# A change to a kernel

A Trainium2 kernel in raw Bass. Each change is traced through the code before it is run; then its result is given, and at the end why.

## The inputs

From the reference program:

~~~python
kernel_name = 'mk_decoder_preln_d1_seqx_r4_9ad3fe'
~~~

The reference program's inputs, by name, type and shape:

~~~text
x: float32 [16, 128, 256]
ctx_1024: float32 [16, 128, 256]
L0_attn_latent_w: float32 [256, 72]
L0_attn_latent_b: float32 [72]
L0_attn_Wd_w: float32 [16, 256, 72]
L0_attn_Wd_b: float32 [16, 72]
L0_attn_out_w: float32 [1152, 256]
L0_attn_out_b: float32 [256]
L0_xattn_w: float32 [1, 1, 256]
L0_xattn_u: float32 [1, 1, 256]
L0_ffn_router_w: float32 [8, 256]
L0_ffn_w_gate: float32 [8, 512, 256]
L0_ffn_w_up: float32 [8, 512, 256]
L0_ffn_w_down: float32 [8, 256, 512]
~~~

## The kernel

This version passes the check below. Parts that the changes do not touch are left out, as marked.

~~~python
import numpy as np
import concourse.bass as bass
from concourse import mybir
from contextlib import ExitStack
B, T, C = 16, 128, 256
H, L = 16, 72
NE, F = 8, 512
GB = 4
NG = B // GB
NU = NG * 16
EPS = 1e-5
class Queue:
    def __init__(self, sem):
        self.sem, self.count, self.ops, self.met = sem, 0, [], {}
    def add(self, make, *waits, sig=True):
        need = {}
        for w in waits:
            if w is None:
                continue
            s, v = w
            need[id(s)] = (s, max(v, need.get(id(s), (s, 0))[1]))
        for s, v in need.values():
            if self.met.get(id(s), 0) < v:
                self.met[id(s)] = v
                self.ops.append(("wait", s, v))
        if sig:
            self.count += 1
        self.ops.append(("do", make, self.sem if sig else None))
        return (self.sem, self.count)
    def dma(self, make, sem, total, *waits):
        self.add(make, *waits, sig=False)
        self.ops[-1] = ("dma", make, sem)
        return (sem, total)
    def play(self, eng):
        for kind, a, b in self.ops:
            if kind == "wait":
                eng.wait_ge(a, b)
            elif kind == "dma":
                a(eng).then_inc(b, 16)
            else:
                i = a(eng)
                if b is not None:
                    i.then_inc(b, 1)
def build(nc, x, ctxin, lw, lb, wd, wdb, ow, ob, xw, xu, rw, wf, out):
# ... lines 45 to 47 left out
    ALU = mybir.AluOpType
    ACT = mybir.ActivationFunctionType
    AX = mybir.AxisListType
    ctx = ExitStack()
    with ctx:
        def sb(name, shape, dt=fp32, stack=ctx):
            return stack.enter_context(nc.sbuf_tensor(name, shape, dt))
        def sem(name):
            return ctx.enter_context(nc.semaphore(name))
        PE, DVE, SC, PL = (Queue(sem(n)) for n in ("s_pe", "s_dve", "s_act", "s_pool"))
        SP = Queue(sem("s_sp"))
        X = sb("X", [128, B, C])
        XN = sb("XN", [128, GB, C])
        EX = sb("EX", [128, GB, C])
# ... lines 62 to 68 left out
        LG = sb("LG", [128, B, NE])
        DW = sb("DW", [128, B, NE])
        with ExitStack() as s0:
            raw = sb("raw", [L, H * C], fp32, s0)
        with ExitStack() as s0:
            sb("pad24", [128, 6144], fp32, s0)
            cxa = sb("cxa", [128, 2048], fp32, s0)
        CX = cxa[:, 0:1024].rearrange("p (b c) -> p b c", b=GB)
        XT2 = [sb(f"XT2_{g}", [128, 2, 2, 512], f32r) for g in range(NG)]
        s1 = ExitStack()
        xnT = sb("xnT", [128, 2, 2, 512], f32r, s1)
        KT = [sb(f"KT{i}", [L, 2, 512], f32r, s1) for i in range(2)]
        V = [sb(f"V{i}", [128, 2, GB, L], f32r, s1) for i in range(2)]
        Vf = sb("Vf", [128, GB, L], fp32, s1)
        qT = [sb(f"qT{i}", [L, 2, 4, 512], f32r, s1) for i in range(2)]
        Wd = sb("Wd", [128, 2, 2, H, L], f32r, s1)
        Ow = sb("Ow", [L, 2, H, C], f32r, s1)
        Lw = sb("Lw", [128, 2, 2, L], f32r, s1)
        obr = sb("obr", [1, 2, C], f32r, s1)
        onr = sb("onr", [1, 128], f32r, s1)
        EB = [sb(f"EB{i}", [128, 4, 128], fp32, s1) for i in range(2)]
        PT = sb("PT", [128, 2, 512], f32r, s1)
        ZT = sb("ZT", [L, 2, 512], f32r, s1)
        maskr = sb("maskr", [128, 4, 128], f32r, s1)
        identr = sb("identr", [128, 128], f32r, s1)
        s1.close()
        WF = [sb(f"WF{i}", [128, 2, 3072], f32r) for i in range(2)]
        SG = [sb(f"SG{i}", [128, 512]) for i in range(2)]
        HF = [sb(f"HF{i}", [128, 512]) for i in range(2)]
        HR = [sb(f"HR{i}", [128, 2, 512], f32r) for i in range(3)]
        P = [ctx.enter_context(nc.psum_tensor(f"P{i}", [128, 512], fp32)) for i in range(6)]
        PO = ctx.enter_context(nc.psum_tensor("PO", [128, 2, 512], fp32))
        QB, SB, PTB, YB, TR = P[0], [P[1], P[2]], P[3], P[4], P[5]
        off = [0]
        def piece(n):
            off[0] += n
            return small[:, off[0] - n:off[0]]
        mv1 = piece(32).rearrange("p (b s) -> p b s", s=2)
        st = piece(24).rearrange("p (b s) -> p b s", s=6)
        rs1 = piece(16)
        ve = piece(16)
        tt = piece(16)
        mv2 = piece(8).rearrange("p (b s) -> p b s", s=2)
        rs2 = piece(4)
        nr = piece(4)
        mr = piece(4)
        NM = [piece(4) for _ in range(2)]
        SM = [piece(4) for _ in range(2)]
# ... lines 117 to 135 left out
        x_in = []
# ... lines 137 to 139 left out
        def load_x(g):
            x_in.append(SP.dma(lambda e: e.dma_start(X[:, GB * g:GB * g + GB, :], xv[:, GB * g:GB * g + GB, :]), s_x[g], 16))
        load_x(0)
        n_small = 0
        for dst, src in ((lbc[0:L, :], lb.rearrange("(l a) -> l a", a=1)),
                         (lbb, lb.rearrange("(a l) -> a l", a=1).broadcast_to([128, L])),
                         (wdb_s[0:L, :], wdb), (xws, xw), (xus, xu), (rwf, rw),
                         (obf[0:1, :], ob.rearrange("(a c) -> a c", a=1)), (rLw, lw)):
# ... lines 148 to 164 left out
        def rsqrt(v, y, n, *waits):
            t = DVE.add(lambda e: e.tensor_scalar(y.bitcast(i32), v.bitcast(i32), -0.5, 1597463007.0, ALU.mult, ALU.add), *waits)
            for _ in range(3):
                t = DVE.add(lambda e: e.tensor_tensor(tt[:, 0:n], y, y, ALU.mult), t)
                t = DVE.add(lambda e: e.scalar_tensor_tensor(out=tt[:, 0:n], in0=tt[:, 0:n], scalar=-0.5, in1=v, op0=ALU.mult, op1=ALU.mult), t)
                t = DVE.add(lambda e: e.scalar_tensor_tensor(out=y, in0=tt[:, 0:n], scalar=1.5, in1=y, op0=ALU.add, op1=ALU.mult), t)
            return t
        def stats(b0, mv, y, *waits):
            ts = [DVE.add(lambda e, b=b: e.bn_stats(st[:, b, :], X[:, b0 + b, :]), *waits) for b in range(GB)]
            for b in range(GB):
                t = DVE.add(lambda e, b=b: e.bn_aggr(mv[:, b, :], st[:, b, :]), ts[b])
            t = DVE.add(lambda e: e.tensor_scalar(ve[:, 0:GB], mv[:, :, 1], EPS, None, ALU.add), t)
            return rsqrt(ve[:, 0:GB], y, GB, t)
        def split(hi, lo, src, *waits):
            a = SC.add(lambda e: e.activation(hi, src, ACT.Copy), *waits)
            return a, DVE.add(lambda e: e.tensor_tensor(lo, src, hi.bitcast(fp32), ALU.subtract), a)
        def split_bias(hi, lo, src, bias, *waits):
            a = SC.add(lambda e: e.activation(hi, src, ACT.Identity, bias=bias), *waits)
            return a, DVE.add(lambda e: e.scalar_tensor_tensor(out=lo, in0=src, scalar=bias, in1=hi.bitcast(fp32),
                                                               op0=ALU.add, op1=ALU.subtract), a)
        def mm3(o, lt, rt_, start, stop, *waits, skip=False):
            for n, (a, b) in enumerate(((0, 0), (0, 1), (1, 0))):
                r = PE.add(lambda e, a=a, b=b, s=start and n == 0, z=stop and n == 2:
                           e.matmul(o, lt(a), rt_(b), start=s, stop=z, skip_group_check=skip),
                           *(waits if n == 0 else ()), sig=stop and n == 2)
            return r
        state = {"tr": [None, None], "xn": None}
        def tr_free():
            return state["tr"]
# ... lines 194 to 201 left out
        def d0_fill():
            d = []
            for k in range(2):
                d.append(PL.add(lambda e, k=k: e.tensor_scalar(D0[:, k, :], arena[:, 0:517], ew[:, k:k + 1], None, ALU.add), ew_ok, zero_ok))
            t = None
            for k in range(2):
                t = PL.add(lambda e, k=k: e.memset(D0[:, k, 0:517:129], 0.0), d[k])
            return t
        ln1 = {}
        last_q = {}
        kv = {}
        def ln1_stats(g):
            t = stats(GB * g, mv1[:, GB * g:GB * g + GB, :], rs1[:, GB * g:GB * g + GB], x_in[g])
            ln1[g] = t
        def transposed(dst, w_free):
            done = []
            for k in range(2):
                for b in range(GB):
                    p = PE.add(lambda e, b=b, k=k: e.transpose(TR[:, 128 * b:128 * b + 128], XN[:, b, 128 * k:128 * k + 128], ident[:, :]),
                               state["xn"], ident_ok, *tr_free(), sig=b == GB - 1)
                r = split(dst[:, 0, k, :], dst[:, 1, k, :], TR[:, :], p, w_free)
                state["tr"] = list(r)
                done += r
            state["xn_free"] = p
            return done
        state["xn_free"] = on_ok
        def normalise(b0, mv, y, *waits):
            for b in range(GB):
                t = PL.add(lambda e, b=b: e.tensor_scalar(XN[:, b, :], X[:, b0 + b, :], mv[:, b, 0:1], y[:, b:b + 1],
                                                          ALU.subtract, ALU.mult), state["xn_free"], *waits)
            state["xn"] = t
        def stage_a(g):
            normalise(GB * g, mv1[:, GB * g:GB * g + GB, :], rs1[:, GB * g:GB * g + GB], ln1[g])
            xt = transposed(xnT, last_q.get(g - 1))
            i = g % 2
            old = kv_free.get(g - 2, ())
            for k in range(2):
                p = mm3(QB[0:L, :], lambda a, k=k: Lw[:, a, k, :], lambda a, k=k: xnT[:, a, k, :], k == 0, k == 1,
                        *xt, *lw_ok, *state.get("qb", ()))
            kt = split_bias(KT[i][:, 0, :], KT[i][:, 1, :], QB[0:L, :], lbc[0:L, :], p, *old)
            state["qb"] = kt
            for b in range(GB):
                for k in range(2):
                    p = mm3(TR[:, L * b:L * b + L], lambda a, k=k, b=b: xnT[:, a, k, 128 * b:128 * b + 128],
                            lambda a, k=k: Lw[:, a, k, :], k == 0, k == 1, *tr_free())
            bb = lbb.unsqueeze(1).broadcast_to([128, GB, L])
            t = DVE.add(lambda e: e.tensor_tensor(Vf[:, :, :], TR[:, 0:GB * L].rearrange("p (b l) -> p b l", b=GB), bb, ALU.add),
                        p, small_in, state.get("vf_free"))
            state["tr"] = [t, None]
            v = split(V[i][:, 0], V[i][:, 1], Vf[:, :, :], t, *old)
            state["vf_free"] = v[1]
            kv[g] = (kt, v)
        kv_free = {}
        q_ok = {}
        s_read = {}
        def q_head(hg, j):
            g, h, i = hg // 4, 4 * (hg % 4) + j, hg % 2
            for k in range(2):
                p = mm3(QB[0:L, :], lambda a, k=k: Wd[:, a, k, h, :], lambda a, k=k: xnT[:, a, k, :], k == 0, k == 1,
                        *(wd_ok if k == 0 else ()), *state["qb"])
            last_q[g] = p
            r = split_bias(qT[i][:, 0, j, :], qT[i][:, 1, j, :], QB[0:L, :], wdb_s[0:L, h:h + 1], p, wdb_ok, s_read.get(4 * (hg - 2) + 3))
            state["qb"] = r
            q_ok.setdefault(hg, []).extend(r)
        ep, ev, FA, FB, FC = (arena[:, 518 * i:518 * i + 517] for i in range(5))
# ... lines 267 to 273 left out
        def fwd(a):
            return a[:, 0:516].rearrange("p (b j) -> p b j", j=129)[:, :, 0:128]
        def bwd(a):
            return a[:, 1:517].rearrange("p (b j) -> p b j", j=129)[:, :, 1:129]
        def stage_w(g, k):
            cin = ctx_in[g]
            tv = TR[:, :].rearrange("p (b j) -> p b j", j=128)
            for b in range(GB):
                p = PE.add(lambda e, b=b: e.transpose(TR[:, 128 * b:128 * b + 128], CX[:, b, 128 * k:128 * k + 128], ident[:, :]),
                           cin, ident_ok, *tr_free(), sig=b == GB - 1)
            state["cx_free"] = p
            a1 = SC.add(lambda e: e.activation(epv, tv, ACT.Exp), p, zero_ok, *ar["f"])
            a2 = SC.add(lambda e: e.activation(cuv, tv, ACT.Exp, bias=xus[:, k:k + 1]), small_in)
            d1 = DVE.add(lambda e: e.tensor_tensor(evv, tv, epv, ALU.mult), a1, a2)
            d2 = DVE.add(lambda e: e.tensor_tensor(cwv, tv, cuv, ALU.mult), a2)
            state["tr"] = [d2, a2]
            f1 = DVE.add(lambda e: e.tensor_tensor_scan(FA, D0[:, k, :], ep, 0.0, ALU.mult, ALU.add), d0_ok, a1, *ar["f"])
            f2 = DVE.add(lambda e: e.tensor_tensor_scan(FB[:, ::-1], D0[:, k, ::-1], ep[:, ::-1], 0.0, ALU.mult, ALU.add))
            g1 = DVE.add(lambda e: e.tensor_tensor_scan(FC, D0[:, k, :], ev, 0.0, ALU.mult, ALU.add), d1)
            p1 = PL.add(lambda e: e.tensor_tensor(cuv, cuv, fwd(FA), ALU.add), f1, a2, d2)
            p2 = PL.add(lambda e: e.tensor_tensor(cuv, cuv, bwd(FB), ALU.add), f2, p1)
            g2 = DVE.add(lambda e: e.tensor_tensor_scan(FA[:, ::-1], D0[:, k, ::-1], ev[:, ::-1], 0.0, ALU.mult, ALU.add), p1)
            p3 = PL.add(lambda e: e.tensor_tensor(cwv, cwv, fwd(FC), ALU.add), g1, d2)
            p4 = PL.add(lambda e: e.tensor_tensor(cwv, cwv, bwd(FA), ALU.add), g2, p3)
            last = []
            for key, src, dst, ok in (("d", cuv, WKd, p2), ("n", cwv, WKn, p4)):
                for b in range(GB):
                    p = PE.add(lambda e, b=b, src=src: e.transpose(TR[:, 128 * b:128 * b + 128], src[:, b, :], ident[:, :]),
                               ok, *tr_free(), sig=b == GB - 1)
                last.append(p)
                a = SC.add(lambda e, dst=dst: e.activation(dst[:, :, 128 * k:128 * k + 128], tv, ACT.Copy), p, wk_free[key])
                state["tr"] = [a, None]
                wk_ok[key] = a
            ar["f"] = (last[0], last[1], g2, p4)
            state["cx_free"] = last[1]
            if k == 1 and g + 1 < NG:
                ctx_in.append(SP.dma(lambda e: e.dma_start(CX, cv[:, GB * (g + 1):GB * (g + 2), :]), s_c, 16 * (g + 2),
                                     state["cx_free"]))
        exp_ok, p_ok, pt_ok, y_done, z_ok, o_done, t_done = {}, {}, {}, {}, {}, {}, {}
        def unit(n):
            return n // 16, (n % 16) // 4, n % 4
        def stage_s(n):
            g, hq, b = unit(n)
            i, S = (n // 4) % 2, SB[n % 2]
            k = KT[g % 2]
            p = PE.add(lambda e: e.matmul(S[:, :], identr[:, :], maskr[:, :, :].rearrange("p a b -> p (a b)"), start=True, stop=False,
                                          skip_group_check=True), idr_ok, mask_ok, exp_ok.get(n - 2), sig=False)
            for j in range(4):
                p = mm3(S[:, 128 * j:128 * j + 128], lambda a, j=j: qT[i][:, a, j, 128 * b:128 * b + 128],
                        lambda a: k[:, a, 128 * b:128 * b + 128], False, True, *(q_ok[n // 4] + list(kv[g][0]) if j == 0 else ()), skip=True)
            s_read[n] = p
            Sv = S[:, :].rearrange("p (h s) -> p h s", h=4)
            d = DVE.add(lambda e: e.tensor_reduce(NM[n % 2], Sv, AX.X, ALU.max, negate=True), p, exp_ok.get(n - 2))
            for j in range(4):
                a = SC.add(lambda e, j=j: e.activation(EB[n % 2][:, j, :], S[:, 128 * j:128 * j + 128], ACT.Exp, bias=NM[n % 2][:, j:j + 1],
                                                       accum_out=SM[n % 2][:, j:j + 1]), d, t_done.get(n - 2), p_ok.get(n - 2))
            exp_ok[n] = a
            d = DVE.add(lambda e: e.reciprocal(SM[n % 2], SM[n % 2]), a)
            p_ok[n] = PL.add(lambda e: e.tensor_tensor(EB[n % 2][:, :, :], EB[n % 2][:, :, :],
                                                       SM[n % 2].unsqueeze(2).broadcast_to([128, 4, 128]), ALU.mult), d)
        def stage_t(n):
            for j in range(4):
                p = PE.add(lambda e, j=j: e.transpose(PTB[:, 128 * j:128 * j + 128], EB[n % 2][:, j, :], ident[:, :]),
                           p_ok[n], ident_ok, *pt_ok.get(n - 1, ()), sig=j == 3)
            t_done[n] = p
            pt_ok[n] = split(PT[:, 0, :], PT[:, 1, :], PTB[:, :], p, y_done.get(n - 1))
        def stage_y(n):
            g, hq, b = unit(n)
            v = V[g % 2]
            y_done[n] = mm3(YB[0:L, :], lambda a: v[:, a, b, :], lambda a: PT[:, a, :], True, True,
                            *pt_ok[n], *kv[g][1], *z_ok.get(n - 1, ()))
            kv_free[g] = (s_read[n], y_done[n])
            z_ok[n] = split(ZT[:, 0, :], ZT[:, 1, :], YB[0:L, :], y_done[n], o_done.get(n - 1))
        def stage_o(n):
            g, hq, b = unit(n)
            o = PO[:, b // 2, 256 * (b % 2):256 * (b % 2) + 256]
            if hq == 0:
                for a in range(2):
                    PE.add(lambda e, a=a: e.matmul(o, onr[:, :], obr[:, a, :], start=a == 0 and b % 2 == 0, stop=False, skip_group_check=True),
                           on_ok, *ob_ok, state.get("o_free"), sig=False)
            for j in range(4):
                h = 4 * hq + j
                p = mm3(o, lambda a, j=j: ZT[:, a, 128 * j:128 * j + 128], lambda a, h=h: Ow[:, a, h, :], False, j == 3,
                        *z_ok[n], *ow_ok, skip=True)
            o_done[n] = p
        ev_ = {}
        def e_add(g):
            v = X[:, GB * g:GB * g + GB, :]
            t = DVE.add(lambda e: e.tensor_tensor(v, PO[:, :, :].rearrange("p a (b c) -> p (a b) c", b=2), v, ALU.add),
                        o_done[16 * g + 15], state["xn"])
            state["o_free"] = t
            ev_["x1"] = t
        def e_ln2(g):
            t = stats(GB * g, mv2, rs2, ev_["x1"], ev_.get("nr_free"))
            a = DVE.add(lambda e: e.tensor_scalar(nr, rs2, -1.0, None, ALU.mult), t)
            ev_["nr"] = DVE.add(lambda e: e.tensor_tensor(mr, mv2[:, :, 0], rs2, ALU.mult), t)
        def e_sig(g):
            for b in range(GB):
                a = SC.add(lambda e, b=b: e.activation(EX[:, b, :], X[:, GB * g + b, :], ACT.Exp, bias=mr[:, b:b + 1], scale=nr[:, b:b + 1]),
                           ev_["nr"], mask_ok, ev_.get("x2"))
            ev_["nr_free"] = a
            ev_["d"] = DVE.add(lambda e: e.scalar_tensor_tensor(out=EX[:, :, :].rearrange("p b c -> p (b c)"),
                                                                in0=EX[:, :, :].rearrange("p b c -> p (b c)"), scalar=1.0,
                                                                in1=WKd[:, :, :].rearrange("p b c -> p (b c)"), op0=ALU.add, op1=ALU.mult),
                               a, wk_ok["d"])
            wk_free["d"] = ev_["d"]
        def e_rec(g, b):
            r = DVE.add(lambda e: e.reciprocal(EX[:, b, :], EX[:, b, :]), ev_["d"])
            p = PL.add(lambda e: e.tensor_tensor(EX[:, b, :], EX[:, b, :], WKn[:, b, :], ALU.mult), r, wk_ok["n"])
            wk_free["n"] = p
            ev_["x2"] = PL.add(lambda e: e.tensor_tensor(X[:, GB * g + b, :], X[:, GB * g + b, :], EX[:, b, :], ALU.add), p, ev_["nr_free"])
        def e_ln3(g):
            t = stats(GB * g, mv2, rs2, ev_["x2"], ev_["nr_free"])
            normalise(GB * g, mv2, rs2, t)
        xt2_ok = {}
        def e_xt(g):
            free = [wsp for wsp in (ev_.get("raw_free"),) if wsp is not None]
            w = state["cx_free"] if g == NG - 1 else None
            xt2_ok[g] = transposed(XT2[g], w)
            for b in range(GB):
                for k in range(2):
                    p = mm3(TR[:, NE * b:NE * b + NE], lambda a, k=k, b=b: XT2[g][:, a, k, 128 * b:128 * b + 128],
                            lambda a, k=k: rwr[:, a, k, :], k == 0, k == 1, *xt2_ok[g], *rw_ok, *tr_free())
            t = DVE.add(lambda e: e.tensor_copy(LG[:, GB * g:GB * g + GB, :], TR[:, 0:GB * NE].rearrange("p (b e) -> p b e", e=NE)), p)
            state["tr"] = [t, None]
            ev_["lg"] = t
        dw_ok = {}
        def router(g):
            s = LG[:, GB * g:GB * g + GB, :]
            ab, a1, keep, key, oh1, s2, e1, e2, m8, dlt, oh2, k2, red, red2 = (rt[:, i] for i in range(14))
            def bc(a):
                return a.unsqueeze(2).broadcast_to([128, GB, NE])
            m1, i1, z1, m2, i2, z2 = (
                red[:, 0, 0:4], red[:, 1, 0:4], red[:, 2, 0:4], red[:, 3, 0:4], red2[:, 0, 0:4], red2[:, 1, 0:4])
            add = DVE.add
            def tt_(o, p, q, op, *w):
                return add(lambda e: e.tensor_tensor(o, p, q, op), *w)
            def stt(o, p, sc, q, op0, op1, *w):
                return add(lambda e: e.scalar_tensor_tensor(out=o, in0=p, scalar=sc, in1=q, op0=op0, op1=op1), *w)
            n_abs = add(lambda e: e.tensor_scalar(ab, s, -1.0, None, ALU.mult), ev_["lg"], ev_.get("router"))
            n_abs = tt_(ab, ab, s, ALU.max, n_abs)
            t = add(lambda e: e.tensor_reduce(m1, s, AX.X, ALU.max), ev_["lg"])
            ta = tt_(a1, s, bc(m1), ALU.is_lt, t)
            ta = stt(key, a1, float(NE), ios, ALU.mult, ALU.add, ta, ios_ok)
            ta = add(lambda e: e.tensor_reduce(i1, key, AX.X, ALU.min), ta)
            ta = tt_(oh1, ios, bc(i1), ALU.is_equal, ta)
            ts2 = stt(s2, oh1, -3.0e38, s, ALU.mult, ALU.add, ta)
            def gate(m, sc, oh, z, e_, *w):
                f = tt_(a1, ab, bc(m), ALU.max, *w)
                d = tt_(dlt, bc(m), s, ALU.subtract, *w)
                f = stt(keep, a1, 0.02, dlt, ALU.mult, ALU.is_ge, f, d)
                d = tt_(m8, sc, bc(m), ALU.subtract, *w)
                x_ = SC.add(lambda e: e.activation(e_, m8, ACT.Exp), d)
                f = tt_(e_, e_, keep, ALU.mult, x_, f)
                f = add(lambda e: e.tensor_reduce(z, e_, AX.X, ALU.add), f)
                return add(lambda e: e.reciprocal(z, z), f)
            z1_ok = gate(m1, s, oh1, z1, e1, t, n_abs, ta)
            t = add(lambda e: e.tensor_reduce(m2, s2, AX.X, ALU.max), ts2)
            tb = tt_(a1, s2, bc(m2), ALU.is_lt, t, z1_ok)
            tb = stt(key, a1, float(NE), ios, ALU.mult, ALU.add, tb)
            tb = add(lambda e: e.tensor_reduce(i2, key, AX.X, ALU.min), tb)
            tb = tt_(oh2, ios, bc(i2), ALU.is_equal, tb)
            z2_ok = gate(m2, s2, oh2, z2, e2, t, tb)
            c = tt_(oh1, oh1, bc(z1), ALU.mult, z1_ok, ts2)
            d = tt_(oh2, oh2, bc(z2), ALU.mult, z2_ok)
            dw_ok[g] = ev_["router"] = tt_(DW[:, GB * g:GB * g + GB, :], oh1, oh2, ALU.add, c, d)
        ios = piece(32).rearrange("p (b e) -> p b e", e=NE)
        ios_ok = DVE.add(lambda e: e.tensor_copy(ios, io.bitcast(i32)), iota_ok)
        ln1_stats(0)
        wd_ok = [SC.add(lambda e: e.activation(Wd[:, 0], rWd, ACT.Copy, scale=0.25), wd_in)]
        wd_ok.append(DVE.add(lambda e: e.scalar_tensor_tensor(out=Wd[:, 1].rearrange("p k h l -> p (k h l)"),
                                                              in0=rWd.rearrange("p k h l -> p (k h l)"), scalar=0.25,
                                                              in1=Wd[:, 0].bitcast(fp32).rearrange("p k h l -> p (k h l)"),
                                                              op0=ALU.mult, op1=ALU.subtract), wd_ok[0]))
        stage_a(0)
        zero_ok = PL.add(lambda e: e.memset(arena[:, :], 0.0), *wd_ok, *lw_ok)
        d0_ok = d0_fill()
        for j in range(4):
            q_head(0, j)
        ow_ok = list(split(Ow[:, 0], Ow[:, 1], rOw, ow_in))
        raw_done = (wd_ok[0], wd_ok[1], ow_ok[0], ow_ok[1])
        wf_in, wf_ok = {}, {}
        wfv = arena[:, 0:3072]
        def load_wf(e_):
            wf_in[e_] = SP.dma(lambda e: e.dma_start(wfv, wf[e_]), s_f, 16 * (e_ + 1),
                               *(ar["f"] if e_ == 0 else wf_ok[e_ - 1]))
        hooks = {}
        def at(n, f, *a):
            hooks.setdefault(n, []).append((f, a))
        for g in range(NG):
            at(16 * g + 9, stage_w, g, 0)
            at(16 * g + 12, stage_w, g, 1)
            if g:
                at(16 * g - 6, ln1_stats, g)
            s = 16 * (g + 1) + 2
            at(s, e_add, g)
            at(s + 1, e_ln2, g)
            at(s + 2, e_sig, g)
            for b in range(GB):
                at(s + 3 + b // 2, e_rec, g, b)
            at(s + 5, e_ln3, g)
            at(s + 6, e_xt, g)
            at(s + 7, router, g)
        at(16 * NG - 2, load_wf, 0)
        for n in range(NU + 3):
            if n < NU and n % 16 == 12 and n // 16 + 1 < NG:
                stage_a(n // 16 + 1)
            if 2 <= n < NU + 2:
                stage_t(n - 2)
            if n < NU:
                stage_s(n)
            if n >= 3:
                stage_o(n - 3)
            if n // 4 + 1 < 4 * NG and n < NU:
                q_head(n // 4 + 1, n % 4)
            if 2 <= n < NU + 2:
                stage_y(n - 2)
            for f, a in hooks.pop(n, ()):
                f(*a)
        att_done = (o_done[NU - 1], (SC.sem, SC.count), (DVE.sem, DVE.count), (PL.sem, PL.count))
        GP, UP = [P[0], P[1]], [P[2], P[3]]
        def split_wf(e_):
            i = e_ % 2
            w = ffn_last.get(e_ - 2)
            ww = (wf_in[e_], w) + (att_done if e_ < 2 else ())
            out_ = []
            for a, b in ((0, 1024), (1024, 2048), (2048, 3072)):
                h = DVE.add(lambda e, a=a, b=b: e.tensor_copy(WF[i][:, 0, a:b], wfv[:, a:b]), *ww)
                out_.append(PL.add(lambda e, a=a, b=b: e.tensor_tensor(WF[i][:, 1, a:b], wfv[:, a:b], WF[i][:, 0, a:b].bitcast(fp32), ALU.subtract), h))
            wf_ok[e_] = (h, out_[-1])
            return out_
        down_done, ffn_last = {}, {}
        wparts = {}
        wparts[0] = split_wf(0)
        units = [(e_, tc, fc) for e_ in range(NE) for tc in range(NG) for fc in range(4)]
        gu_done, g_read, h_ok, hr_free, sg_free, comb = {}, {}, {}, {}, {}, {}
        OBK = [PO, None]
        O2 = [P[4], P[5]]
        def obank(m, t):
            return (PO[:, t // 2, 256 * (t % 2):256 * (t % 2) + 256] if m % 2 == 0 else
                    O2[t // 2][:, 256 * (t % 2):256 * (t % 2) + 256])
        def up_stage(u):
            e_, tc, fc = units[u]
            w = WF[e_ % 2]
            i, r = u % 2, u % 3
            gate = w[:, :, 0:1024].rearrange("p a (k f) -> p a k f", k=2)
            up = w[:, :, 1024:2048].rearrange("p a (k f) -> p a k f", k=2)
            extra = att_done if u < 4 else ()
            for k in range(2):
                p1 = mm3(GP[i][:, :], lambda a, k=k: gate[:, a, k, 128 * fc:128 * fc + 128], lambda a, k=k: XT2[tc][:, a, k, :],
                         k == 0, k == 1, wparts[e_][0], *xt2_ok[tc], *g_read.get(u - 2, ()), *extra)
            for k in range(2):
                p2 = mm3(UP[i][:, :], lambda a, k=k: up[:, a, k, 128 * fc:128 * fc + 128], lambda a, k=k: XT2[tc][:, a, k, :],
                         k == 0, k == 1, wparts[e_][1])
            a = SC.add(lambda e: e.activation(SG[i][:, :], GP[i][:, :], ACT.Silu), p1, *g_read.get(u - 2, ()), *extra)
            d = DVE.add(lambda e: e.tensor_tensor(HF[i][:, :], SG[i][:, :], UP[i][:, :], ALU.mult), a, p2, *h_ok.get(u - 2, ()), *extra)
            g_read[u] = (a, d)
            hi = SC.add(lambda e: e.activation(HR[r][:, 0, :], HF[i][:, :], ACT.Copy), d, hr_free.get(u - 3))
            lo = DVE.add(lambda e: e.tensor_tensor(HR[r][:, 1, :], HF[i][:, :], HR[r][:, 0, :].bitcast(fp32), ALU.subtract), hi)
            h_ok[u] = (hi, lo)
        def down_stage(u):
            e_, tc, fc = units[u]
            m, i = u // 4, u % 3
            dn = WF[e_ % 2][:, :, 2048:3072].rearrange("p a (f d) -> p a f d", f=4)
            for t in range(GB):
                p = mm3(obank(m, t), lambda a, t=t: HR[i][:, a, 128 * t:128 * t + 128], lambda a: dn[:, a, fc, :],
                        fc == 0 and t % 2 == 0, fc == 3 or t == 3, *h_ok[u], wparts[e_][2], *(comb.get(m - 2, ())),
                        *((state["tr"][0], state["tr"][1], state["o_free"]) if m < 2 else ()), skip=True)
            hr_free[u] = p
            if fc == 3:
                ts = []
                for t in range(GB):
                    b = GB * tc + t
                    ts.append(DVE.add(lambda e, t=t, b=b: e.scalar_tensor_tensor(out=X[:, b, :], in0=obank(m, t), scalar=DW[:, b, e_:e_ + 1],
                                                                            in1=X[:, b, :], op0=ALU.mult, op1=ALU.add),
                                      p, dw_ok[tc], ev_["x2"], *comb.get(m - NG, ())))
                comb[m] = tuple(ts)
                if tc == NG - 1:
                    ffn_last[e_] = p
                if e_ == NE - 1:
                    ov = out.rearrange("b t c -> t b c")
                    SP.dma(lambda e: e.dma_start(ov[:, GB * tc:GB * tc + GB, :], X[:, GB * tc:GB * tc + GB, :]), s_out, 16 * (tc + 1), *ts)
        for u in range(len(units)):
            for f, a in hooks.pop(NU + 3 + u, ()):
                f(*a)
            e_, tc, fc = units[u]
            if tc == 0 and fc == 1 and e_ + 1 < NE:
                load_wf(e_ + 1)
            if tc == 1 and fc == 1 and e_ + 1 < NE:
                wparts[e_ + 1] = split_wf(e_ + 1)
            up_stage(u)
            if u > 1:
                down_stage(u - 2)
        down_stage(len(units) - 2)
        down_stage(len(units) - 1)
        SP.ops.append(("wait", s_out, 16 * NG))
        assert not hooks
        block = ctx.enter_context(nc.Block())
        @block.sync
        def _(eng):
            SP.play(eng)
        @block.tensor
        def _(eng):
            PE.play(eng)
        @block.vector
        def _(eng):
            DVE.play(eng)
        @block.scalar
        def _(eng):
            SC.play(eng)
        @block.gpsimd
        def _(eng):
            PL.play(eng)
# ... lines 587 to 605 left out
def kernel(**inputs):
    import concourse.bacc as bacc
    from concourse.bass_utils import run_bass_kernel_spmd as run
    nc = bacc.Bacc("TRN2", target_bir_lowering=False, num_devices=1)
    arrays = _lay(inputs)
    args = {n: nc.dram_tensor(n, a.shape, mybir.dt.from_np(a.dtype), kind="ExternalInput").ap() for n, a in arrays.items()}
    out = nc.dram_tensor("out", (B, T, C), mybir.dt.float32, kind="ExternalOutput").ap()
    build(nc, **args, out=out)
    r = run(nc, [arrays], core_ids=[0])
    return r.results[0]["out"]
~~~

## The check

Each version is built for the chip and then run in the instruction-level simulator with its race detector on. The run must end, and the outputs must be finite and agree with the reference within bounds. A version can fail by a data race, a semaphore race, a deadlock, NaN or inf, wrong values, a read of memory that it has not written, or a refusal by the build. The simulator fills memory that was never written with NaN and refuses most reads of bytes that still belong to an earlier tile.

## Change 1, to the kernel above

~~~diff
--- before.py
+++ after.py
@@ -71,17 +71,18 @@
         with ExitStack() as s0:
             raw = sb("raw", [L, H * C], fp32, s0)
         with ExitStack() as s0:
-            sb("pad24", [128, 6144], fp32, s0)
+            sb("pad16", [128, 4096], fp32, s0)
+            xnTb = sb("xnTb", [128, 2, 2, 512], f32r, s0)
             cxa = sb("cxa", [128, 2048], fp32, s0)
         CX = cxa[:, 0:1024].rearrange("p (b c) -> p b c", b=GB)
         XT2 = [sb(f"XT2_{g}", [128, 2, 2, 512], f32r) for g in range(NG)]
         s1 = ExitStack()
-        xnT = sb("xnT", [128, 2, 2, 512], f32r, s1)
+        xnTa = sb("xnTa", [128, 2, 2, 512], f32r, s1)
+        Wd = sb("Wd", [128, 2, 2, H, L], f32r, s1)
         KT = [sb(f"KT{i}", [L, 2, 512], f32r, s1) for i in range(2)]
         V = [sb(f"V{i}", [128, 2, GB, L], f32r, s1) for i in range(2)]
         Vf = sb("Vf", [128, GB, L], fp32, s1)
         qT = [sb(f"qT{i}", [L, 2, 4, 512], f32r, s1) for i in range(2)]
-        Wd = sb("Wd", [128, 2, 2, H, L], f32r, s1)
         Ow = sb("Ow", [L, 2, H, C], f32r, s1)
         Lw = sb("Lw", [128, 2, 2, L], f32r, s1)
         obr = sb("obr", [1, 2, C], f32r, s1)
@@ -92,6 +93,7 @@
         maskr = sb("maskr", [128, 4, 128], f32r, s1)
         identr = sb("identr", [128, 128], f32r, s1)
         s1.close()
+        xnTs = [xnTa, xnTb]
         WF = [sb(f"WF{i}", [128, 2, 3072], f32r) for i in range(2)]
         SG = [sb(f"SG{i}", [128, 512]) for i in range(2)]
         HF = [sb(f"HF{i}", [128, 512]) for i in range(2)]
@@ -165,16 +167,20 @@
         def rsqrt(v, y, n, *waits):
             t = DVE.add(lambda e: e.tensor_scalar(y.bitcast(i32), v.bitcast(i32), -0.5, 1597463007.0, ALU.mult, ALU.add), *waits)
             for _ in range(3):
+                yield
                 t = DVE.add(lambda e: e.tensor_tensor(tt[:, 0:n], y, y, ALU.mult), t)
                 t = DVE.add(lambda e: e.scalar_tensor_tensor(out=tt[:, 0:n], in0=tt[:, 0:n], scalar=-0.5, in1=v, op0=ALU.mult, op1=ALU.mult), t)
                 t = DVE.add(lambda e: e.scalar_tensor_tensor(out=y, in0=tt[:, 0:n], scalar=1.5, in1=y, op0=ALU.add, op1=ALU.mult), t)
             return t
         def stats(b0, mv, y, *waits):
-            ts = [DVE.add(lambda e, b=b: e.bn_stats(st[:, b, :], X[:, b0 + b, :]), *waits) for b in range(GB)]
+            ts = [DVE.add(lambda e, b=b: e.bn_stats(st[:, b, :], X[:, b0 + b, :]), *waits) for b in range(2)]
+            yield
+            ts += [DVE.add(lambda e, b=b: e.bn_stats(st[:, b, :], X[:, b0 + b, :]), *waits) for b in range(2, 4)]
+            yield
             for b in range(GB):
                 t = DVE.add(lambda e, b=b: e.bn_aggr(mv[:, b, :], st[:, b, :]), ts[b])
             t = DVE.add(lambda e: e.tensor_scalar(ve[:, 0:GB], mv[:, :, 1], EPS, None, ALU.add), t)
-            return rsqrt(ve[:, 0:GB], y, GB, t)
+            return (yield from rsqrt(ve[:, 0:GB], y, GB, t))
         def split(hi, lo, src, *waits):
             a = SC.add(lambda e: e.activation(hi, src, ACT.Copy), *waits)
             return a, DVE.add(lambda e: e.tensor_tensor(lo, src, hi.bitcast(fp32), ALU.subtract), a)
@@ -211,17 +217,17 @@
         last_q = {}
         kv = {}
         def ln1_stats(g):
-            t = stats(GB * g, mv1[:, GB * g:GB * g + GB, :], rs1[:, GB * g:GB * g + GB], x_in[g])
-            ln1[g] = t
-        def transposed(dst, w_free):
+            ln1[g] = yield from stats(GB * g, mv1[:, GB * g:GB * g + GB, :], rs1[:, GB * g:GB * g + GB], x_in[g])
+        def transposed(dst, w_free, *more):
             done = []
             for k in range(2):
                 for b in range(GB):
                     p = PE.add(lambda e, b=b, k=k: e.transpose(TR[:, 128 * b:128 * b + 128], XN[:, b, 128 * k:128 * k + 128], ident[:, :]),
                                state["xn"], ident_ok, *tr_free(), sig=b == GB - 1)
-                r = split(dst[:, 0, k, :], dst[:, 1, k, :], TR[:, :], p, w_free)
+                r = split(dst[:, 0, k, :], dst[:, 1, k, :], TR[:, :], p, w_free, *more)
                 state["tr"] = list(r)
                 done += r
+                yield
             state["xn_free"] = p
             return done
         state["xn_free"] = on_ok
@@ -232,7 +238,10 @@
             state["xn"] = t
         def stage_a(g):
             normalise(GB * g, mv1[:, GB * g:GB * g + GB, :], rs1[:, GB * g:GB * g + GB], ln1[g])
-            xt = transposed(xnT, last_q.get(g - 1))
+            yield
+            xnT = xnTs[g % 2]
+            xt = yield from transposed(xnT, last_q.get(g - 2))
+            xt_ok[g] = xt
             i = g % 2
             old = kv_free.get(g - 2, ())
             for k in range(2):
@@ -240,10 +249,14 @@
                         *xt, *lw_ok, *state.get("qb", ()))
             kt = split_bias(KT[i][:, 0, :], KT[i][:, 1, :], QB[0:L, :], lbc[0:L, :], p, *old)
             state["qb"] = kt
+            yield
             for b in range(GB):
+                if b == 2:
+                    yield
                 for k in range(2):
                     p = mm3(TR[:, L * b:L * b + L], lambda a, k=k, b=b: xnT[:, a, k, 128 * b:128 * b + 128],
                             lambda a, k=k: Lw[:, a, k, :], k == 0, k == 1, *tr_free())
+            yield
             bb = lbb.unsqueeze(1).broadcast_to([128, GB, L])
             t = DVE.add(lambda e: e.tensor_tensor(Vf[:, :, :], TR[:, 0:GB * L].rearrange("p (b l) -> p b l", b=GB), bb, ALU.add),
                         p, small_in, state.get("vf_free"))
@@ -252,13 +265,15 @@
             state["vf_free"] = v[1]
             kv[g] = (kt, v)
         kv_free = {}
+        xt_ok = {}
         q_ok = {}
         s_read = {}
         def q_head(hg, j):
             g, h, i = hg // 4, 4 * (hg % 4) + j, hg % 2
+            xnT = xnTs[g % 2]
             for k in range(2):
                 p = mm3(QB[0:L, :], lambda a, k=k: Wd[:, a, k, h, :], lambda a, k=k: xnT[:, a, k, :], k == 0, k == 1,
-                        *(wd_ok if k == 0 else ()), *state["qb"])
+                        *(wd_ok + xt_ok[g] if k == 0 else ()), *state["qb"])
             last_q[g] = p
             r = split_bias(qT[i][:, 0, j, :], qT[i][:, 1, j, :], QB[0:L, :], wdb_s[0:L, h:h + 1], p, wdb_ok, s_read.get(4 * (hg - 2) + 3))
             state["qb"] = r
@@ -281,20 +296,24 @@
             for b in range(GB):
                 p = PE.add(lambda e, b=b: e.transpose(TR[:, 128 * b:128 * b + 128], CX[:, b, 128 * k:128 * k + 128], ident[:, :]),
                            cin, ident_ok, *tr_free(), sig=b == GB - 1)
-            state["cx_free"] = p
+            yield
             a1 = SC.add(lambda e: e.activation(epv, tv, ACT.Exp), p, zero_ok, *ar["f"])
             a2 = SC.add(lambda e: e.activation(cuv, tv, ACT.Exp, bias=xus[:, k:k + 1]), small_in)
             d1 = DVE.add(lambda e: e.tensor_tensor(evv, tv, epv, ALU.mult), a1, a2)
             d2 = DVE.add(lambda e: e.tensor_tensor(cwv, tv, cuv, ALU.mult), a2)
             state["tr"] = [d2, a2]
+            yield
             f1 = DVE.add(lambda e: e.tensor_tensor_scan(FA, D0[:, k, :], ep, 0.0, ALU.mult, ALU.add), d0_ok, a1, *ar["f"])
             f2 = DVE.add(lambda e: e.tensor_tensor_scan(FB[:, ::-1], D0[:, k, ::-1], ep[:, ::-1], 0.0, ALU.mult, ALU.add))
+            yield
             g1 = DVE.add(lambda e: e.tensor_tensor_scan(FC, D0[:, k, :], ev, 0.0, ALU.mult, ALU.add), d1)
             p1 = PL.add(lambda e: e.tensor_tensor(cuv, cuv, fwd(FA), ALU.add), f1, a2, d2)
             p2 = PL.add(lambda e: e.tensor_tensor(cuv, cuv, bwd(FB), ALU.add), f2, p1)
             g2 = DVE.add(lambda e: e.tensor_tensor_scan(FA[:, ::-1], D0[:, k, ::-1], ev[:, ::-1], 0.0, ALU.mult, ALU.add), p1)
+            yield
             p3 = PL.add(lambda e: e.tensor_tensor(cwv, cwv, fwd(FC), ALU.add), g1, d2)
             p4 = PL.add(lambda e: e.tensor_tensor(cwv, cwv, bwd(FA), ALU.add), g2, p3)
+            yield
             last = []
             for key, src, dst, ok in (("d", cuv, WKd, p2), ("n", cwv, WKn, p4)):
                 for b in range(GB):
@@ -304,6 +323,7 @@
                 a = SC.add(lambda e, dst=dst: e.activation(dst[:, :, 128 * k:128 * k + 128], tv, ACT.Copy), p, wk_free[key])
                 state["tr"] = [a, None]
                 wk_ok[key] = a
+                yield
             ar["f"] = (last[0], last[1], g2, p4)
             state["cx_free"] = last[1]
             if k == 1 and g + 1 < NG:
@@ -364,13 +384,15 @@
             state["o_free"] = t
             ev_["x1"] = t
         def e_ln2(g):
-            t = stats(GB * g, mv2, rs2, ev_["x1"], ev_.get("nr_free"))
+            t = yield from stats(GB * g, mv2, rs2, ev_["x1"], ev_.get("nr_free"))
             a = DVE.add(lambda e: e.tensor_scalar(nr, rs2, -1.0, None, ALU.mult), t)
             ev_["nr"] = DVE.add(lambda e: e.tensor_tensor(mr, mv2[:, :, 0], rs2, ALU.mult), t)
         def e_sig(g):
             for b in range(GB):
                 a = SC.add(lambda e, b=b: e.activation(EX[:, b, :], X[:, GB * g + b, :], ACT.Exp, bias=mr[:, b:b + 1], scale=nr[:, b:b + 1]),
                            ev_["nr"], mask_ok, ev_.get("x2"))
+                if b == 1:
+                    yield
             ev_["nr_free"] = a
             ev_["d"] = DVE.add(lambda e: e.scalar_tensor_tensor(out=EX[:, :, :].rearrange("p b c -> p (b c)"),
                                                                 in0=EX[:, :, :].rearrange("p b c -> p (b c)"), scalar=1.0,
@@ -383,13 +405,14 @@
             wk_free["n"] = p
             ev_["x2"] = PL.add(lambda e: e.tensor_tensor(X[:, GB * g + b, :], X[:, GB * g + b, :], EX[:, b, :], ALU.add), p, ev_["nr_free"])
         def e_ln3(g):
-            t = stats(GB * g, mv2, rs2, ev_["x2"], ev_["nr_free"])
+            t = yield from stats(GB * g, mv2, rs2, ev_["x2"], ev_["nr_free"])
             normalise(GB * g, mv2, rs2, t)
         xt2_ok = {}
         def e_xt(g):
-            free = [wsp for wsp in (ev_.get("raw_free"),) if wsp is not None]
-            w = state["cx_free"] if g == NG - 1 else None
-            xt2_ok[g] = transposed(XT2[g], w)
+            yield
+            w = {2: last_q.get(3), 3: state["cx_free"]}.get(g)
+            xt2_ok[g] = yield from transposed(XT2[g], w, *ow_ok)
+            yield
             for b in range(GB):
                 for k in range(2):
                     p = mm3(TR[:, NE * b:NE * b + NE], lambda a, k=k, b=b: XT2[g][:, a, k, 128 * b:128 * b + 128],
@@ -413,6 +436,7 @@
             n_abs = add(lambda e: e.tensor_scalar(ab, s, -1.0, None, ALU.mult), ev_["lg"], ev_.get("router"))
             n_abs = tt_(ab, ab, s, ALU.max, n_abs)
             t = add(lambda e: e.tensor_reduce(m1, s, AX.X, ALU.max), ev_["lg"])
+            yield
             ta = tt_(a1, s, bc(m1), ALU.is_lt, t)
             ta = stt(key, a1, float(NE), ios, ALU.mult, ALU.add, ta, ios_ok)
             ta = add(lambda e: e.tensor_reduce(i1, key, AX.X, ALU.min), ta)
@@ -422,30 +446,39 @@
                 f = tt_(a1, ab, bc(m), ALU.max, *w)
                 d = tt_(dlt, bc(m), s, ALU.subtract, *w)
                 f = stt(keep, a1, 0.02, dlt, ALU.mult, ALU.is_ge, f, d)
+                yield
                 d = tt_(m8, sc, bc(m), ALU.subtract, *w)
                 x_ = SC.add(lambda e: e.activation(e_, m8, ACT.Exp), d)
+                yield
                 f = tt_(e_, e_, keep, ALU.mult, x_, f)
                 f = add(lambda e: e.tensor_reduce(z, e_, AX.X, ALU.add), f)
                 return add(lambda e: e.reciprocal(z, z), f)
-            z1_ok = gate(m1, s, oh1, z1, e1, t, n_abs, ta)
+            yield
+            z1_ok = yield from gate(m1, s, oh1, z1, e1, t, n_abs, ta)
+            yield
             t = add(lambda e: e.tensor_reduce(m2, s2, AX.X, ALU.max), ts2)
             tb = tt_(a1, s2, bc(m2), ALU.is_lt, t, z1_ok)
             tb = stt(key, a1, float(NE), ios, ALU.mult, ALU.add, tb)
             tb = add(lambda e: e.tensor_reduce(i2, key, AX.X, ALU.min), tb)
             tb = tt_(oh2, ios, bc(i2), ALU.is_equal, tb)
-            z2_ok = gate(m2, s2, oh2, z2, e2, t, tb)
+            yield
+            z2_ok = yield from gate(m2, s2, oh2, z2, e2, t, tb)
+            yield
             c = tt_(oh1, oh1, bc(z1), ALU.mult, z1_ok, ts2)
             d = tt_(oh2, oh2, bc(z2), ALU.mult, z2_ok)
             dw_ok[g] = ev_["router"] = tt_(DW[:, GB * g:GB * g + GB, :], oh1, oh2, ALU.add, c, d)
         ios = piece(32).rearrange("p (b e) -> p b e", e=NE)
         ios_ok = DVE.add(lambda e: e.tensor_copy(ios, io.bitcast(i32)), iota_ok)
-        ln1_stats(0)
+        def run_all(it):
+            for _ in it:
+                pass
+        run_all(ln1_stats(0))
         wd_ok = [SC.add(lambda e: e.activation(Wd[:, 0], rWd, ACT.Copy, scale=0.25), wd_in)]
         wd_ok.append(DVE.add(lambda e: e.scalar_tensor_tensor(out=Wd[:, 1].rearrange("p k h l -> p (k h l)"),
                                                               in0=rWd.rearrange("p k h l -> p (k h l)"), scalar=0.25,
                                                               in1=Wd[:, 0].bitcast(fp32).rearrange("p k h l -> p (k h l)"),
                                                               op0=ALU.mult, op1=ALU.subtract), wd_ok[0]))
-        stage_a(0)
+        run_all(stage_a(0))
         zero_ok = PL.add(lambda e: e.memset(arena[:, :], 0.0), *wd_ok, *lw_ok)
         d0_ok = d0_fill()
         for j in range(4):
@@ -457,68 +490,90 @@
         def load_wf(e_):
             wf_in[e_] = SP.dma(lambda e: e.dma_start(wfv, wf[e_]), s_f, 16 * (e_ + 1),
                                *(ar["f"] if e_ == 0 else wf_ok[e_ - 1]))
-        hooks = {}
-        def at(n, f, *a):
-            hooks.setdefault(n, []).append((f, a))
-        for g in range(NG):
-            at(16 * g + 9, stage_w, g, 0)
-            at(16 * g + 12, stage_w, g, 1)
+        def side(g):
+            if g + 1 < NG:
+                yield from ln1_stats(g + 1)
+                yield from stage_a(g + 1)
+                yield
             if g:
-                at(16 * g - 6, ln1_stats, g)
-            s = 16 * (g + 1) + 2
-            at(s, e_add, g)
-            at(s + 1, e_ln2, g)
-            at(s + 2, e_sig, g)
+                yield from e_second(g - 1)
+            if g < NG:
+                yield from stage_w(g, 0)
+                yield from stage_w(g, 1)
+                if g == NG - 1:
+                    load_wf(0)
+            if g:
+                if g < NG:
+                    yield from e_third(g - 1)
+                else:
+                    yield from e_third(g - 1)
+        def e_second(g):
+            yield from e_ln2(g)
+            yield
+            yield from e_sig(g)
+            yield
             for b in range(GB):
-                at(s + 3 + b // 2, e_rec, g, b)
-            at(s + 5, e_ln3, g)
-            at(s + 6, e_xt, g)
-            at(s + 7, router, g)
-        at(16 * NG - 2, load_wf, 0)
+                e_rec(g, b)
+                yield
+        def e_third(g):
+            yield from e_ln3(g)
+            yield from e_xt(g)
+            yield
+            yield from router(g)
+        ffn_last, wparts = {}, {}
+        def split_wf(e_):
+            i = e_ % 2
+            ww = (wf_in[e_], last_q[NG - 1] if e_ == 0 else att_done[0], *(att_done if e_ == 1 else ()), ffn_last.get(e_ - 2))
+            parts = []
+            for a, b in ((0, 1024), (1024, 2048), (2048, 3072)):
+                h = DVE.add(lambda e, a=a, b=b: e.tensor_copy(WF[i][:, 0, a:b], wfv[:, a:b]), *ww)
+                q = DVE if e_ == 0 else PL
+                parts.append(q.add(lambda e, a=a, b=b: e.tensor_tensor(WF[i][:, 1, a:b], wfv[:, a:b], WF[i][:, 0, a:b].bitcast(fp32), ALU.subtract), h))
+            wf_ok[e_] = (h, parts[-1])
+            return parts
+        work = iter(())
+        used = []
+        def turn(k=1):
+            for _ in range(k):
+                if next(work, 0) == 0:
+                    return
+                used[-1] += 1
         for n in range(NU + 3):
-            if n < NU and n % 16 == 12 and n // 16 + 1 < NG:
-                stage_a(n // 16 + 1)
+            if n in (0, 19, 35, 51):
+                assert next(work, 0) == 0, "side work is left over"
+                work = side(n // 16)
+                used.append(0)
             if 2 <= n < NU + 2:
                 stage_t(n - 2)
+            turn()
             if n < NU:
                 stage_s(n)
+            turn()
             if n >= 3:
                 stage_o(n - 3)
+            turn()
             if n // 4 + 1 < 4 * NG and n < NU:
                 q_head(n // 4 + 1, n % 4)
             if 2 <= n < NU + 2:
                 stage_y(n - 2)
-            for f, a in hooks.pop(n, ()):
-                f(*a)
+            turn()
+            if n >= 18 and (n - 2) % 16 == 0:
+                e_add((n - 2) // 16 - 1)
+            if n == 65:
+                wparts[0] = split_wf(0)
         att_done = (o_done[NU - 1], (SC.sem, SC.count), (DVE.sem, DVE.count), (PL.sem, PL.count))
         GP, UP = [P[0], P[1]], [P[2], P[3]]
-        def split_wf(e_):
-            i = e_ % 2
-            w = ffn_last.get(e_ - 2)
-            ww = (wf_in[e_], w) + (att_done if e_ < 2 else ())
-            out_ = []
-            for a, b in ((0, 1024), (1024, 2048), (2048, 3072)):
-                h = DVE.add(lambda e, a=a, b=b: e.tensor_copy(WF[i][:, 0, a:b], wfv[:, a:b]), *ww)
-                out_.append(PL.add(lambda e, a=a, b=b: e.tensor_tensor(WF[i][:, 1, a:b], wfv[:, a:b], WF[i][:, 0, a:b].bitcast(fp32), ALU.subtract), h))
-            wf_ok[e_] = (h, out_[-1])
-            return out_
-        down_done, ffn_last = {}, {}
-        wparts = {}
-        wparts[0] = split_wf(0)
         units = [(e_, tc, fc) for e_ in range(NE) for tc in range(NG) for fc in range(4)]
         gu_done, g_read, h_ok, hr_free, sg_free, comb = {}, {}, {}, {}, {}, {}
-        OBK = [PO, None]
-        O2 = [P[4], P[5]]
-        def obank(m, t):
-            return (PO[:, t // 2, 256 * (t % 2):256 * (t % 2) + 256] if m % 2 == 0 else
-                    O2[t // 2][:, 256 * (t % 2):256 * (t % 2) + 256])
+        def obank(t):
+            return PO[:, t // 2, 256 * (t % 2):256 * (t % 2) + 256]
         def up_stage(u):
             e_, tc, fc = units[u]
             w = WF[e_ % 2]
             i, r = u % 2, u % 3
             gate = w[:, :, 0:1024].rearrange("p a (k f) -> p a k f", k=2)
             up = w[:, :, 1024:2048].rearrange("p a (k f) -> p a k f", k=2)
-            extra = att_done if u < 4 else ()
+            extra = att_done if u < 3 else ()
             for k in range(2):
                 p1 = mm3(GP[i][:, :], lambda a, k=k: gate[:, a, k, 128 * fc:128 * fc + 128], lambda a, k=k: XT2[tc][:, a, k, :],
                          k == 0, k == 1, wparts[e_][0], *xt2_ok[tc], *g_read.get(u - 2, ()), *extra)
@@ -536,15 +591,14 @@
             m, i = u // 4, u % 3
             dn = WF[e_ % 2][:, :, 2048:3072].rearrange("p a (f d) -> p a f d", f=4)
             for t in range(GB):
-                p = mm3(obank(m, t), lambda a, t=t: HR[i][:, a, 128 * t:128 * t + 128], lambda a: dn[:, a, fc, :],
-                        fc == 0 and t % 2 == 0, fc == 3 or t == 3, *h_ok[u], wparts[e_][2], *(comb.get(m - 2, ())),
-                        *((state["tr"][0], state["tr"][1], state["o_free"]) if m < 2 else ()), skip=True)
+                p = mm3(obank(t), lambda a, t=t: HR[i][:, a, 128 * t:128 * t + 128], lambda a: dn[:, a, fc, :],
+                        fc == 0 and t % 2 == 0, fc == 3 or t == 3, *h_ok[u], wparts[e_][2], *comb.get(m - 1, (state["o_free"],)), skip=True)
             hr_free[u] = p
             if fc == 3:
                 ts = []
                 for t in range(GB):
                     b = GB * tc + t
-                    ts.append(DVE.add(lambda e, t=t, b=b: e.scalar_tensor_tensor(out=X[:, b, :], in0=obank(m, t), scalar=DW[:, b, e_:e_ + 1],
+                    ts.append(DVE.add(lambda e, t=t, b=b: e.scalar_tensor_tensor(out=X[:, b, :], in0=obank(t), scalar=DW[:, b, e_:e_ + 1],
                                                                             in1=X[:, b, :], op0=ALU.mult, op1=ALU.add),
                                       p, dw_ok[tc], ev_["x2"], *comb.get(m - NG, ())))
                 comb[m] = tuple(ts)
@@ -553,21 +607,25 @@
                 if e_ == NE - 1:
                     ov = out.rearrange("b t c -> t b c")
                     SP.dma(lambda e: e.dma_start(ov[:, GB * tc:GB * tc + GB, :], X[:, GB * tc:GB * tc + GB, :]), s_out, 16 * (tc + 1), *ts)
+        assert next(work, 0) == 0
+        work = side(NG)
+        used.append(0)
         for u in range(len(units)):
-            for f, a in hooks.pop(NU + 3 + u, ()):
-                f(*a)
             e_, tc, fc = units[u]
             if tc == 0 and fc == 1 and e_ + 1 < NE:
                 load_wf(e_ + 1)
             if tc == 1 and fc == 1 and e_ + 1 < NE:
                 wparts[e_ + 1] = split_wf(e_ + 1)
+            turn()
             up_stage(u)
+            turn()
             if u > 1:
                 down_stage(u - 2)
+            turn()
         down_stage(len(units) - 2)
         down_stage(len(units) - 1)
         SP.ops.append(("wait", s_out, 16 * NG))
-        assert not hooks
+        print("side turns", used)
         block = ctx.enter_context(nc.Block())
         @block.sync
         def _(eng):
~~~

### Trace

1. The diff, in order.
 - Layout: `pad24` (24 KiB) becomes `pad16` (16 KiB) plus `xnTb` (8 KiB), with `cxa` after them. `xnT` becomes `xnTa`, `Wd` moves up behind it, and `xnTs = [xnTa, xnTb]`.
 - `rsqrt`, `stats`, `ln1_stats`, `transposed`, `stage_a`, `stage_w`, `e_ln2`, `e_sig`, `e_ln3`, `e_xt` and `router` become generators with `yield`s.
 - `transposed` takes `*more`. `stage_a` picks `xnTs[g % 2]`, waits on `last_q.get(g - 2)` and stores `xt_ok[g]`. `q_head` picks the buffer and waits on `xt_ok[g]`.
 - `stage_w` drops the early `cx_free`.
 - `e_xt` takes `w = {2: last_q.get(3), 3: state["cx_free"]}.get(g)` and `*ow_ok`.
 - Hooks are replaced by `side(g)`, four `turn()`s per loop trip, restarts at n = 0, 19, 35, 51, and `e_add` at n = 18, 34, 50, 66.
 - `split_wf(0)` moves to n == 65, its subtraction to DVE.
 - `obank` uses PO only, `comb.get(m - 1, ...)`, `extra` for u < 3. `side(NG)` runs inside the FFN loop.

2. Space and aliases. 16 + 8 + 8 KiB equals the old 24 + 8, so the peak of that stack is unchanged. XT2_0..3 are 2·2·512·4 = 8 KiB each and start where `raw` and `pad16` start. XT2_0 and XT2_1 lie on `pad16`/`raw`, XT2_2 lies at 16..24 KiB, exactly on `xnTb`, and XT2_3 lies on the first 8 KiB of `cxa`, which starts with `CX` (1024 fp32 = 4 KiB). In s1, `xnTa` (8 KiB) and `Wd` (18 KiB) lie under WF0 (24 KiB) and the head of WF1.

3. Who uses `xnTb`? `stage_a(1)` and `stage_a(3)` write it and read it; `q_head` reads it for g = 1 and g = 3. For `stage_a(3)`, run from n = 35, the wait is `last_q.get(1)`, whose last head is hg 7 at n = 24..27, so that value is final. For `stage_a(2)`, from n = 19, `last_q[0]` is final at n = 11. `kv_free.get(0)` is final at n = 17. These close.

4. Do the side lists fit their windows?
 - `side(1)`: `ln1_stats` 5 yields, `stage_a` 6, one more, so 12; `e_second` 12; two `stage_w` of 7; `e_third` 5 + 4 + 1 + 9 = 19. The sum is 57, against 16·4 = 64 turns, so the assertion at n = 35 holds.
 - `side(2)` has the same 57 and `side(0)` has 26 against 76.
 - `side(3)`, with no `stage_a`, has 12 + 14 + 19 = 45 from n = 51 to 66, also within 64.

5. Is `last_q.get(3)` final when `e_xt(2)` reads it? Group 3 heads are recorded by `q_head(n // 4 + 1, n % 4)` for hg 12..15, which is n = 44..59. The final one is `q_head(15, 3)` at n = 59. So `e_xt(2)` must compute `w` after that call.
 - `side(3)` starts at n = 51. `e_second(2)`: `stats` 2 + `rsqrt` 3 = 5, `yield` 6, `e_sig` 7, `yield` 8, four `e_rec` 9..12.
 - `stage_w(3, 0)`: yields after the transposes, after `state["tr"] = [d2, a2]`, after f2, after g2, after p4, and two in the key loop: 7, so 13..19. `stage_w(3, 1)`: 20..26. Then `load_wf(0)`.
 - `e_ln3(2)`: 27..31. Then `normalise`, and the opening `yield` of `e_xt` is 32.
 - Turn k runs the code between yield k−1 and yield k, so `w` is computed in turn 33.
 - n = 51 holds turns 1..4, n = 52 holds 5..8, n = 58 holds 29..32, so n = 59 holds 33..36. Turn 33 is the first one of n = 59, right after `stage_t(57)`.
 - `q_head(15, 3)` of the same trip comes after turn 35. At turn 33, `last_q[3]` is therefore still the ticket of `q_head(15, 2)` from n = 58.
 The wait is one head short.

6. What is recorded around it at n = 59?
 - Turn 33: PE transposes for k = 0 into TR, then `split(XT2_2[:, 0, 0], XT2_2[:, 1, 0], ...)` on SC and DVE, waiting on p, the stale w, and `ow_ok`.
 - `stage_s(59)`.
 - Turn 34: PE transposes for k = 1, waiting on `state["tr"]`, the two k = 0 split tickets; then the k = 1 split on SC (`XT2_2[:, 0, 1]`) and DVE (`XT2_2[:, 1, 1]`), waiting on their p.
 - `stage_o(56)`. Turn 35: end of `transposed`, then the `yield` of `e_xt`.
 - `q_head(15, 3)`: `xnT = xnTs[1]`, i.e. `xnTb`, read as `xnT[:, a, k, :]` for both a and both k.
 PE reads bytes of XT2_2 after that tile's writes have been issued.

7. Does anything order the k = 1 split against the reads of `q_head(15, 3)`? On PE, between the k = 1 transposes and `q_head`, the waits are those of `stage_o(56)` (`z_ok[56]`, recorded at n = 58, and `ow_ok`) and of `q_head` itself: `wd_ok`, `xt_ok[3]`, and `state["qb"]` of `q_head(15, 2)`. All are SC/DVE tickets older than the k = 1 split. The other way, the split waits on p of its transposes, which precede `q_head` on PE, and on the stale w. Neither direction has an edge. The Trainium skill's overview states that engines run in parallel and meet only through semaphores, so SC and DVE writes to the k = 1 halves of `xnTb` and PE's reads of them are an unordered pair. The next PE wait on those tickets, in the router `mm3` through `xt2_ok[g]`, is in turn 36, too late.

8. The k = 0 halves: PE waits for the k = 0 split in turn 34, before `q_head(15, 3)`. Those reads are ordered, but after the overwrite, so head 15 of group 3 gets the third-norm data of group 2 in place of its own xn. This alone spoils values for units of hg 15, whatever the race does.

9. Remaining places, briefly.
 - `split_wf(0)` at n = 65: `wf_in[0]` exists since turn 27 and `last_q[3]` is final by then; `att_done` is not evaluated for e_ = 0. WF0 covers `xnTa` and 16 of 18 KiB of `Wd`, both last read by PE heads up to that ticket.
 - `XT2_3` waits on `cx_free` = last[1] of `stage_w(3, 1)`, which follows the CX transposes on PE.
 - `xnTb`'s earlier contents are not under `raw` (16 KiB), so `stage_a(1)` early is free of it; what else the left-out lines place there is not shown.
 - `obank` on PO only: `comb.get(m - 1, (state["o_free"],))` guards both banks.
 - TR keeps one user at a time, as all its users after `stage_a(0)`, which is recorded whole before the loop, are in the side work, and all carry `tr_free()`.

10. Weighing. The early reading of `last_q[3]` in turn 33 follows from fixed yield counts and holds on every schedule. It yields both an unordered pair on the k = 1 halves of `xnTb`/XT2_2 and ordered wrong data on the k = 0 halves. The race detector would meet the unordered access during the run, before outputs are compared, so a data race is the expected first report, with wrong values behind it.

Verdict before the run: it fails with a data race (chance of passing: 5 in 100).

### Result

The version read memory that it had not written, or went out of bounds.

~~~text
RuntimeError: Attempt to read data for sbuf tensor xnTb (id: 20) accessed memory that's potentially conflicting with
  - XT2_2 (line 54, 
~~~

## Trying a fix

Steps 5 to 8 found it: the xnTb bytes refused, in the message as cut, to XT2_2 are those read by `q_head(15, 3)` after `e_xt(2)` began writing in turn 33. The repair must hold `e_xt(2)` until that head is recorded; only then is `last_q[3]` final.

~~~diff
--- before.py
+++ after.py
@@ -411,4 +411,6 @@
         def e_xt(g):
             yield
+            while g == 2 and len(q_ok.get(15, ())) < 8:
+                yield
             w = {2: last_q.get(3), 3: state["cx_free"]}.get(g)
             xt2_ok[g] = yield from transposed(XT2[g], w, *ow_ok)
~~~

Each head adds two tickets to `q_ok[15]`, so eight appear only after `q_head(15, 3)`. Turns 33, 34 and 35 then yield, and turn 36 takes the final `last_q[3]`; the XT2_2 splits wait for the last read of xnTb. `side(3)` grows from 45 to 48 yields, within 64 turns. The remaining risk is a fault after n = 59, in the FFN overlap or at left-out lines, which the first stop hid. Chance of passing: 85 in 100.

The patched version passed the check.

The run confirms that holding `e_xt(2)` until `q_ok[15]` holds eight tickets removes the refusal, and that the longer `side(3)` still ends in its window; the patched version was not run on a chip. The patch cures the fault. Its price is three turns of `side(3)`: `e_xt(2)` is recorded from turn 36, the last of n = 59, in place of turn 33. Holding all of `e_xt(2)` is one repair and not the only one: its k = 0 PE transposes write TR and do not touch `xnTb`, so they need not follow `q_head(15, 3)`; the lookup of `w`, the splits and the k = 1 transposes, which wait for the k = 0 splits, have to.

## Why change 1 failed

The deciding rule is the check's own: most reads of bytes that belong to another tile are refused, even where the overwrite is ordered before them. In the kernel before the change `XT2_2` lay on `pad24`, which nothing uses. A chip would compute wrong values: by the code's own waits, head 15 of group 3 multiplies group 2's third-norm data, at least in its k = 0 half.

The trace in hindsight. Steps 5 to 8 hold on recount. The false move is in step 10. Step 8 proved that the k = 0 halves are overwritten, in order, before they are read, but step 10 filed this as "ordered wrong data" and assumed that it would surface behind a data race. The check's text says the simulator "refuses most reads of bytes that still belong to an earlier tile", and here reader and writer use two names: the read itself is refused.

Step 10 also ranked the two faults the wrong way round: the k = 0 read comes after the overwrite on every schedule, and on PE it comes before the k = 1 read, without which the pair of step 7 is not complete. `q_head` reads k = 0 first. The k = 1 race is absent from the patched version, because its `w` is the final head's ticket.

To carry over. Where a wait takes its ticket by a lookup while the queues are being recorded, and a buffer reuses another's bytes, check that the ticket found at that point covers the last read of the old buffer. If the overwrite is ordered before a read under the old name, expect this simulator, which refuses most such reads, to refuse the read before any value is compared.
